# A change to a kernel

A Trainium2 kernel in raw Bass. Each change is traced through the code before it is run; then its result is given, and at the end why.

## The inputs

From the reference program:

~~~python
kernel_name = 'mk_conv_preact_d2_conv_nhwc128_r4_1607e8'
~~~

The reference program's inputs, by name, type and shape:

~~~text
x: float32 [1, 96, 96, 32]
L0_conv_mask: float32 [1, 96, 96]
L0_conv_ln_gamma: float32 [32]
L0_conv_ln_beta: float32 [32]
L0_conv_w_bias: float32 [4, 32]
L0_conv_wq: float32 [4, 32, 32]
L0_conv_wk: float32 [4, 32, 32]
L0_conv_wv: float32 [4, 32, 32]
L0_conv_wg: float32 [4, 32, 32]
L0_conv_bg: float32 [4, 32]
L0_conv_wo: float32 [32, 128]
L0_conv_bo: float32 [32]
L1_conv_mask: float32 [1, 96, 96]
L1_conv_ln_in_w: float32 [32]
L1_conv_ln_in_b: float32 [32]
L1_conv_a_g_w: float32 [32, 32]
L1_conv_a_g_b: float32 [32]
L1_conv_a_p_w: float32 [32, 32]
L1_conv_a_p_b: float32 [32]
L1_conv_b_g_w: float32 [32, 32]
L1_conv_b_g_b: float32 [32]
L1_conv_b_p_w: float32 [32, 32]
L1_conv_b_p_b: float32 [32]
L1_conv_g_w: float32 [32, 32]
L1_conv_g_b: float32 [32]
L1_conv_ln_out_w: float32 [32]
L1_conv_ln_out_b: float32 [32]
L1_conv_z_w: float32 [32, 32]
L1_conv_z_b: float32 [32]
~~~

## The kernel

This version passes the check below. Parts that the changes do not touch are left out, as marked.

~~~python
from contextlib import ExitStack
import concourse.bass as bass
from concourse import mybir
N = 96
C = 32
H = 4
HD = H * C
COPIES = 4
P = 128
TOKENS = N * N
GROUP = 4
BLOCKS = N // GROUP
GN = GROUP * N
CHUNKS = 4
CB = BLOCKS // CHUNKS
BODY = 8
PAIRS = N // 2
SLOTS = 3
U_SLOTS = 3
GATES = 3
VALUES = 2
PW = (GATES + VALUES) * C
BANK = 512
QUADS = BLOCKS // 4
TRIO = 3
SETS = BLOCKS // TRIO
MASKED = 3
TRI_BANKS = C // GROUP
FIRST_STACK = 4
POOL_QUADS = 2
PIECES = ((2, 3), (4, 5), (0, 1))
EPS = 1e-5
INF = 1e9
def triangle_kernel(nc, x, mask0, gamma0, beta0, w_bias, wq, wk, wv, wg, bg, wo, bo,
# ... lines 35 to 38 left out
    ALU = mybir.AluOpType
    ACT = mybir.ActivationFunctionType
    AX = mybir.AxisListType
    ctx = ExitStack()
    with ctx:
        def sb(name, shape, dt=f32):
            return ctx.enter_context(nc.sbuf_tensor(name, shape, dt))
        def sem(name):
            return ctx.enter_context(nc.semaphore(name))
        maps = sb("maps", [N, 3, BLOCKS, GROUP, C])
        xt = maps[:, 0]
        res = sb("res", [N, BLOCKS, GROUP, C])
        work = maps[:, 1]
        square = maps[:, 2]
        gate_sb = sb("gate_sb", [N, BLOCKS, GROUP, C])
        x_stack = sb("x_stack", [P, GROUP, BLOCKS, N], f32r)
        ident = sb("ident", [P, P])
# ... lines 56 to 70 left out
        wz_in = sb("wz_in", [C, C])
        bg_col = sb("bg_col", [HD, 1])
        bg_half = sb("bg_half", [HD, 1])
        bo_row = sb("bo_row", [N, C])
        norm_in = sb("norm_in", [6, C])
        norm_wide = sb("norm_wide", [6, C, GROUP])
        gb = sb("gb", [P, 6])
# ... lines 78 to 92 left out
        wo_t = sb("wo_t", [HD, C])
# ... lines 94 to 98 left out
        stat = sb("stat", [P, QUADS + 6])
# ... lines 100 to 112 left out
        o_sb = sb("o_sb", [HD, 2, GROUP, N])
        w_wide2 = g_sb.rearrange("p s f n -> p (s f n)")[0:C, 0:C * GROUP].rearrange("p (c f) -> p c f", f=GROUP)
        SHARED = max(3 * BLOCKS * N, 2 * C * N + BLOCKS * N)
        shared = sb("shared", [P, SHARED])
        x_t = shared[:, 0:BLOCKS * N].rearrange("p (b j) -> p b j", j=N)
        raw_t = x_t
        centered_t = shared[:, BLOCKS * N:2 * BLOCKS * N].rearrange("p (b j) -> p b j", j=N)
        squares_t = shared[:, 2 * BLOCKS * N:3 * BLOCKS * N].rearrange("p (b j) -> p b j", j=N)
        x_parts = shared[:, BLOCKS * N:3 * BLOCKS * N].rearrange("p (t b j) -> p t b j", t=2, j=N)
# ... lines 122 to 124 left out
        def by_blocks(v):
            return v.rearrange("j b f c -> j (b f c)").rearrange("j (b c f) -> j b c f", c=C, f=GROUP)
        def by_layer(v, layer):
            return v.rearrange("j b f c -> j b c f") if layer else by_blocks(v)
# ... lines 129 to 156 left out
        psum = ctx.enter_context(nc.psum_tensor("psum", [P, 8 * BANK], f32))
        banks = [psum[:, n * BANK:(n + 1) * BANK] for n in range(8)]
        bank_ug = banks[0]
        bank_o = banks[1]
# ... lines 161 to 164 left out
        x_loaded = [sem(f"x_loaded{f}") for f in range(GROUP)]
        mask_loaded = sem("mask_loaded")
        weights_loaded = sem("weights_loaded")
# ... lines 168 to 181 left out
        rows_split = sem("rows_split")
        mask_split = sem("mask_split")
        mask_spread = sem("mask_spread")
        biased = sem("biased")
        stacks_made = sem("stacks_made")
        raw_transposed = sem("raw_transposed")
        raw_copied = sem("raw_copied")
        chan_total = sem("chan_total")
        chan_mm = sem("chan_mm")
        mean_ready = sem("mean_ready")
        chan_centered = sem("chan_centered")
# ... lines 193 to 244 left out
        y_added = sem("y_added")
# ... lines 246 to 255 left out
        stored = sem("stored")
        def row(v):
            return v.rearrange("(o c) -> o c", o=1)
        def need(eng, s, value):
            if value > 0:
                eng.wait_ge(s, value)
        tri_weights = [a_g_w, b_g_w, g_w, a_p_w]
        tri_biases = [a_g_b, b_g_b, g_b, a_p_b, b_p_b, z_b]
        norm_rows = [gamma0, beta0, ln_in_w, ln_in_b, ln_out_w, ln_out_b]
        T_BEHIND, PV_BEHIND = 2, 3
        U_EARLY = 3
        U_BEFORE = 5
        O_AFTER, Y_AFTER = 4, 6
        STEPS = 2 * (BLOCKS - 1) + Y_AFTER + 1
        def live(k):
            return 0 <= k < PAIRS
        def uses(g):
            return g // 2 + 1
        BIAS_AFTER = 3
        RAW_EARLY = 4
        def raw_bank(q, layer):
            return (q + 4 * layer) % 8
        Z_AFTER = 5
        W_ALL = 3 * HD + H + 6 + C
        CONSTS = 4
        STAGED = 5
        ZEROED = 3
        WEIGHT_DMAS = 16 * (8 + len(norm_rows))
        WEIGHT2_DMAS = 16 * (3 + len(tri_weights) + len(tri_biases))
        def projection_bank(n, f):
            return banks[GROUP * (n % 2) + f]
        def projections(n, at):
            first = GROUP * (n % 2)
            outs = psum[0:N, first * BANK:(first + GROUP) * BANK].rearrange("p (f x) -> p f x", f=GROUP)[:, :, 0:TRIO * PW]
            return outs.rearrange("p f (b c) -> p f b c", b=TRIO)[:, :, :, at]
        def trio(n):
            return slice(TRIO * n, TRIO * n + TRIO)
        def z_bank(q):
            return banks[4 + q] if q < 4 else banks[q - 2]
        def store(eng, f, quads):
            at = slice(4 * quads[0], 4 * quads[-1] + 4)
            eng.dma_start(out[0, f * BLOCKS:(f + 1) * BLOCKS][at].rearrange("b j c -> j b c"),
                          square[:, at, f, :]).then_inc(stored, 16)
        inverse = tok[:, 3].rearrange("j b f -> j (b f)").rearrange("j (f b) -> j b f", f=GROUP)
        def scale_gates(eng, q):
            at = slice(4 * q, 4 * q + 4)
            return eng.tensor_tensor(gate_sb[:, at], gate_sb[:, at], inverse[:, at].unsqueeze(3).to_broadcast([N, 4, GROUP, C]),
                                     ALU.mult)
        def add_residual(eng, q):
            at = slice(4 * q, 4 * q + 4)
            return eng.tensor_tensor(square[:, at], square[:, at], res[:, at], ALU.add)
# ... lines 307 to 321 left out
            def stack(at, blocks, done):
                for k in range(COPIES):
                    sp.dma_start(x_stack[k:P:COPIES, :, at:at + blocks, :].bitcast(f32).rearrange("c f b j -> c f (b j)"),
                                 x_parts[:, k % 2, at:at + blocks, :].rearrange("p b j -> p (b j)")).then_inc(done, 16)
# ... lines 326 to 332 left out
            def stage(g):
                p = g % 2
                sp.dma_start(bias_lo[N:N + 2, p].bitcast(f32),
                             mask_flat[:, g:g + 1, :].to_broadcast([2 * GROUP, H, N])).then_inc(staged[p], 16)
                for t, split_done in enumerate((u_hi, u_lo)):
                    sp.wait_ge(split_done, g + 1)
                    for k in (2 * t, 2 * t + 1):
                        sp.dma_start(
                            u_st[k:P:COPIES, p].bitcast(f32).rearrange("c h f k -> c h (f k)"),
                            u_split[:, g % U_SLOTS, t].bitcast(f32)).then_inc(staged[p], 16)
# ... lines 343 to 365 left out
        def _(pool):
# ... lines 367 to 370 left out
            pool.wait_ge(mask_loaded, 16)
            pool.tensor_scalar(mask_v[:, :], mask_in[:, :], -1.0, INF, ALU.add, ALU.mult).then_inc(mask_split, 1)
            pool.wait_ge(mask_split, 1)
            pool.tensor_copy(mask_parts[:, 0].bitcast(f32r), mask_v[:, :]).then_inc(mask_split, 1)
# ... lines 375 to 380 left out
            for n, at in enumerate(zeros):
                pool.memset(at, 0.0).then_inc(zeroed, 1)
                pool.wait_ge(zeroed, n + 1)
            pool.wait_ge(weights_loaded, WEIGHT_DMAS)
            for to, w in ((wk_wide, wk_in.rearrange("d h c -> d (h c)")), (wv_wide, wv_in[:, :]), (wg_wide, wg_in[:, :])):
                rows, columns = w.shape
                pool.tensor_copy(to.rearrange("p (c k) -> p c k", k=COPIES),
                                 w.unsqueeze(2).to_broadcast([rows, columns, COPIES])).then_inc(copied_fourfold, 1)
            for f in range(GROUP):
                pool.wait_ge(x_loaded[f], 16)
            for n in range(CHUNKS):
                rows = slice(n * CB, (n + 1) * CB)
                pool.tensor_tensor(res[:, rows], xt[:, rows], bo_row[:, None, None, :].to_broadcast([N, CB, GROUP, C]),
                                   ALU.add).then_inc(biased, 1)
            def step_pool(k):
                if live(k - 1):
                    at = probs[:, (k - 1) % SLOTS]
                    rows = slice(2 * (k - 1) % BODY, 2 * (k - 1) % BODY + 2)
                    pool.wait_ge(rden_ready, k)
                    pool.tensor_tensor(at, at, rden[:, rows, :].unsqueeze(3).to_broadcast([N, 2, H, N]),
                                       ALU.mult).then_inc(probs_ready, 1)
                g = (k + U_BEFORE) // 2
                if k % 2 and U_EARLY <= g < BLOCKS:
                    pool.wait_ge(u_copied, g - U_EARLY + 1)
                    pool.wait_ge(staged[(g - U_SLOTS) % 2], 16 * STAGED * uses(g - U_SLOTS))
                    pool.tensor_copy(u_split[:, g % U_SLOTS, 0], u_full[:, :]).then_inc(u_hi, 1)
                    pool.wait_ge(u_hi, g + 1)
                    pool.tensor_tensor(u_split[:, g % U_SLOTS, 1], u_full[:, :], u_split[:, g % U_SLOTS, 0].bitcast(f32),
                                       ALU.subtract).then_inc(u_lo, 1)
# ... lines 410 to 420 left out
            def add_squares():
                for n in range(1, TRI_BANKS - 1):
                    pool.wait_ge(tri_squared, n + 1)
                    need(pool, squares_added, n - 1)
                    pool.tensor_tensor(square_parts, squares[:, 0] if n == 1 else square_parts, squares[:, n],
                                       ALU.add).then_inc(squares_added, 1)
            def finish_quads():
                pool.wait_ge(root_inverted, 1)
                for q in range(POOL_QUADS + 1, QUADS):
                    scale_gates(pool, q).then_inc(gates_scaled, 1)
                for q in range(POOL_QUADS):
                    pool.wait_ge(scaled_more, q + 1)
                    add_residual(pool, q).then_inc(out_more, 1)
# ... lines 434 to 436 left out
        def _(act):
            act.dma_start(mask_in[:, :], mask0[0]).then_inc(mask_loaded, 16)
            act.dma_start(wq_in[:, :, :], wq.rearrange("h d c -> d h c")).then_inc(weights_loaded, 16)
            act.dma_start(wk_in[:, :, :], wk.rearrange("h d c -> d h c")).then_inc(weights_loaded, 16)
            act.dma_start(wv_in[:, :], wv.rearrange("h d c -> (h d) c")).then_inc(weights_loaded, 16)
            act.dma_start(wg_in[:, :], wg.rearrange("h d c -> (h d) c")).then_inc(weights_loaded, 16)
            act.dma_start(wb_in[:, :], w_bias).then_inc(weights_loaded, 16)
            act.dma_start(wo_in[:, :], wo).then_inc(weights_loaded, 16)
            act.dma_start(bg_col[:, :], bg.rearrange("h (d o) -> (h d) o", o=1)).then_inc(weights_loaded, 16)
            act.dma_start(bo_row[:, :], row(bo).to_broadcast([N, C])).then_inc(weights_loaded, 16)
            def raw_copy(q, layer):
                act.wait_ge(raw_transposed, QUADS * layer + q + 1)
                act.activation(raw_t[:, 4 * q:4 * q + 4].rearrange("p b j -> p (b j)"),
                               banks[raw_bank(q, layer)][:, 0:GN], ACT.Copy,
                               accum_out=stat[:, q:q + 1]).then_inc(raw_copied, 1)
            def load_table(n, function):
                act.activation(table[:, n:n + 1], ident[0:1, 0:1], function)
            def norm_front(layer):
                for q in range(layer and RAW_EARLY, QUADS):
                    raw_copy(q, layer)
                if not layer:
                    first_weights()
                act.wait_ge(mean_ready, layer + 1)
                act.activation(squares_t, raw_t, ACT.Square, bias=stat[:, QUADS + 1:QUADS + 2],
                               accum_out=stat[:, QUADS + 2:QUADS + 3]).then_inc(chan_squared, 1)
                if not layer:
                    first_copies()
                act.wait_ge(var_ready, 2 * layer + 1)
                act.activation(stat[:, QUADS + 4:QUADS + 5], stat[:, QUADS + 3:QUADS + 4],
                               ACT.Sqrt).then_inc(root_ready, 1)
                for q in range(QUADS):
                    act.wait_ge(d_done, QUADS * layer + q + 1)
                    act.activation(work[:, 4 * q:4 * q + 4].rearrange("j b f c -> j (b f c)"),
                                   banks[q][0:N, :], ACT.Square).then_inc(d_squared, 1)
                    if not layer and q < GROUP:
                        second_diagonals(q)
                if layer:
                    act.wait_ge(z_prep_mm, 1)
                    act.activation(z_centered, bank_w[:, 0:HD], ACT.Copy)
                    act.activation(z_const, bank_w[0:N, HD:2 * HD], ACT.Copy).then_inc(z_prep_copied, 1)
                act.wait_ge(var_ready, 2 * layer + 2)
                act.activation(tok[:, 2], tok[:, 1], ACT.Sqrt).then_inc(root_ready, 1)
            def first_weights():
                act.wait_ge(weights_loaded, WEIGHT_DMAS)
                act.activation(wq_in[:, :, :], wq_in[:, :, :], ACT.Copy, scale=float(C) ** -0.5).then_inc(wq_scaled, 1)
                act.activation(w_wide[0:H], wb_in[:, :].unsqueeze(2).to_broadcast([H, C, GROUP]), ACT.Copy)
                act.activation(norm_wide[:, :, :], norm_in[:, :].unsqueeze(2).to_broadcast([6, C, GROUP]),
                               ACT.Copy).then_inc(widened, 1)
            def first_copies():
                act.wait_ge(prep_mm, 1)
                act.activation(w_all[:, :], bank_w[:, 0:W_ALL], ACT.Copy).then_inc(prep_copied, 1)
                act.wait_ge(weights2_loaded, WEIGHT2_DMAS)
                act.activation(w_wide2, wz_in[:, :].unsqueeze(2).to_broadcast([C, C, GROUP]),
                               ACT.Copy).then_inc(widened, 1)
            def second_diagonals(f):
                of = members[:, f:f + 1]
                act.wait_ge(prep2_mm, 1)
                act.activation(tri_z[:, f, :], bank_w[:, 0:C], ACT.Copy, scale=of)
                if f == GROUP - 1:
                    act.activation(mask1_t[:, :], bank_w[0:N, C:C + N], ACT.Copy).then_inc(prep2_copied, 1)
# ... lines 497 to 509 left out
            for b in range(QUADS + BIAS_AFTER):
# ... lines 511 to 514 left out
                if b >= BIAS_AFTER:
                    q = b - BIAS_AFTER
                    act.wait_ge(bias_mm, q + 1)
                    act.activation(bias_t[:, 4 * q:4 * q + 4, :].rearrange("p b j -> p (b j)"),
                                   banks[q][0:GROUP * H, 0:GN], ACT.Copy).then_inc(bias_copied, 1)
            def high_part(g):
                act.wait_ge(u_done, g + 1)
                act.activation(u_split[:, g, 0], bank_ug[:, 0:GN], ACT.Copy).then_inc(u_hi, 1)
            def step_act(k):
                if live(k):
# ... lines 525 to 532 left out
                if k % 2 == 0 and 0 <= k // 2 - 1 < BLOCKS:
                    gate_of(k // 2 - 1, (k // 2 - 1) % 2)
                for q in (2 * (k - PAIRS), 2 * (k - PAIRS) + 1):
                    if 0 <= q < RAW_EARLY:
                        raw_copy(q, 1)
            def gate_of(g, p):
                act.wait_ge(g_done, g + 1)
                act.activation(g_sb[:, p].rearrange("p i q -> p (i q)"), bank_ug[:, 0:GN], ACT.Tanh,
                               scale=0.5, bias=bg_half[:, 0:1]).then_inc(g_ready, 1)
            high_part(0)
            act.activation(bg_half[:, :], bg_col[:, :], ACT.Copy, scale=0.5)
# ... lines 544 to 546 left out
            act.activation(bias_lo[0:N, 1], bias_lo[0:N, 0, 0:1].bitcast(f32).to_broadcast([N, GROUP, H, N]),
                           ACT.Copy).then_inc(bias_copy, 1)
            high_part(2)
            for k in range(STEPS):
# ... lines 551 to 554 left out
            def zn_copy(q):
                act.wait_ge(transposed, QUADS + q + 1)
                act.activation(zn_t[:, 4 * q:4 * q + 4, :].rearrange("p b j -> p (b j)"), banks[6 + q % 2][:, 0:GN],
                               ACT.Identity, scale=w_all[:, PW:PW + 1], bias=w_all[:, PW + 1:PW + 2]).then_inc(zn_ready, 1)
# ... lines 559 to 594 left out
        def _(dve):
            chain = [0]
            def link(ins):
                chain[0] += 1
                ins.then_inc(dve_chain, 1)
                dve.wait_ge(dve_chain, chain[0])
            def split(dst, hi, src, lows):
                return dve.scalar_tensor_tensor(dst, hi.bitcast(f32), lows, src, ALU.mult, ALU.add)
# ... lines 603 to 607 left out
            dve.tensor_reduce(members[:, :], ident[:, :].rearrange("p (c f) -> p f c", f=GROUP), AX.X,
                              ALU.add).then_inc(consts_made, 1)
            dve.wait_ge(consts_made, 1)
            link(dve.tensor_scalar(lo_w[:, :], members[:, 2:3], members[:, 3:4], -1.0, ALU.add, ALU.mult))
# ... lines 612 to 614 left out
            dve.tensor_scalar(averaging[:, :, :], per_channel[:, None, :].to_broadcast([P, GROUP, C]), 1.0 / TOKENS,
                              None, ALU.mult).then_inc(consts_made, 1)
            dve.tensor_tensor(centering[:, :, :], ident[:, :].rearrange("p (f c) -> p c f", f=GROUP),
                              per_member[:, None, :].to_broadcast([P, C, GROUP]), ALU.subtract).then_inc(consts_made, 1)
            dve.tensor_scalar(lo_row[:, :], ident[0:2, 1:2], -1.0, None, ALU.mult)
            link(dve.memset(ident_r[N:P, :].bitcast(f32), 0.0))
            dve.memset(ident_r[N:N + 2, :].bitcast(f32), 1.0).then_inc(consts_made, 1)
            def norm_front(src, layer):
                def by_channel(n):
                    return stat[:, QUADS + n:QUADS + n + 1]
                dve.wait_ge(raw_copied, QUADS * (layer + 1))
                dve.tensor_reduce(by_channel(0), stat[:, 0:QUADS], AX.X, ALU.add).then_inc(chan_total, 1)
                dve.wait_ge(chan_mm, 2 * layer + 1)
                dve.tensor_scalar(by_channel(1), bank_stat[:, 0:1], -1.0, None, ALU.mult).then_inc(mean_ready, 1)
                dve.wait_ge(mean_ready, layer + 1)
                dve.tensor_scalar(centered_t, raw_t, by_channel(1), None, ALU.add).then_inc(chan_centered, 1)
                dve.wait_ge(chan_mm, 2 * layer + 2)
                dve.tensor_scalar(by_channel(3), bank_stat[:, 1:2], EPS, None, ALU.add).then_inc(var_ready, 1)
                dve.wait_ge(root_ready, 2 * layer + 1)
                link(dve.reciprocal(by_channel(5), by_channel(4)))
                scaled, unscaled = centering_r[:, :], centering[:, :, :]
                if layer:
                    scaled = scaled.rearrange("p (f c) -> p f c", f=GROUP)
                    unscaled = unscaled.rearrange("p c f -> p f c")
                else:
                    scaled = scaled.rearrange("p (c f) -> p c f", f=GROUP)
                dve.tensor_scalar(scaled, unscaled, by_channel(5), None, ALU.mult).then_inc(centering_ready, 1)
                if not layer:
                    weight_stacks()
                else:
                    z_preparation()
                for q in range(QUADS):
                    at = slice(4 * q, 4 * q + 4)
                    dve.wait_ge(d_squared, QUADS * layer + q + 1)
                    ins = dve.tensor_reduce(tok[:, 0, at], by_layer(work, layer)[:, at].rearrange("j b c f -> j b f c"),
                                            AX.X, ALU.add)
                link(ins)
                inverse_root(2 * layer + 1)
                for q in range(QUADS):
                    at = slice(4 * q, 4 * q + 4)
                    if layer:
                        dve.tensor_tensor(square[:, at],
                                          banks[q][0:N, :].rearrange("j (b f c) -> j b f c", c=C, f=GROUP),
                                          tok[:, 3, at].unsqueeze(3).to_broadcast([N, 4, GROUP, C]),
                                          ALU.mult).then_inc(normed, 1)
                    else:
                        dve.tensor_tensor(by_blocks(square)[:, at],
                                          banks[q][0:N, :].rearrange("j (b c f) -> j b c f", c=C, f=GROUP),
                                          tok[:, 3, at].unsqueeze(2).to_broadcast([N, 4, C, GROUP]),
                                          ALU.mult).then_inc(normed, 1)
            def inverse_root(before):
                dve.tensor_scalar(tok[:, 1], tok[:, 0], 1.0 / C, EPS, ALU.mult, ALU.add).then_inc(var_ready, 1)
                dve.wait_ge(root_ready, before + 1)
                link(dve.reciprocal(tok[:, 3], tok[:, 2]))
            def z_preparation():
                dve.scalar_tensor_tensor(z_centering.rearrange("p (c f) -> p c f", f=GROUP),
                                         members[:, None, :].to_broadcast([P, C, GROUP]), -1.0 / C,
                                         ident[:, :].rearrange("p (c f) -> p c f", f=GROUP), ALU.mult, ALU.add)
                dve.tensor_scalar(z_scaled, tri_z[:, :, :].rearrange("p f c -> p (f c)"), gb[:, 4:5], None, ALU.mult)
                dve.tensor_copy(beta_wide, gb[:, 5:6].to_broadcast([P, N])).then_inc(z_prepared, 1)
            def weight_stacks():
                dve.wait_ge(prep_copied, 1)
                link(dve.tensor_copy(w_hi[:, :], w_all[:, 0:3 * HD]))
                for n, dst in enumerate((wa_st, wv_st, wg_st)):
                    to = dst[:, :] if n else dst[:, :].rearrange("p (c h) -> p h c", h=H)
                    hi, w = (t[:, n * HD:(n + 1) * HD] for t in (w_hi, w_all))
                    if not n:
                        hi, w = (v.rearrange("p (h c) -> p h c", h=H) for v in (hi, w))
                    split(to, hi, w, lo_w[:, 0:1]).then_inc(stacks_made, 1)
            def chunk(n):
                return slice(n * CB, (n + 1) * CB)
            def gate_z(q):
                at = slice(4 * q, 4 * q + 4)
                dve.wait_ge(z_done, q + 1)
                return dve.tensor_tensor(square[:, at], z_bank(q)[0:N, :].rearrange("p (b f c) -> p b f c", f=GROUP, c=C),
                                         gate_sb[:, at], ALU.mult)
            def add_deviations(n):
                dve.wait_ge(deviated, n + 1)
                link(dve.tensor_tensor(sum_parts, deviations[:, 0] if n == 1 else sum_parts, deviations[:, n], ALU.add))
            def tri_statistics():
# ... lines 695 to 712 left out
                dve.tensor_scalar(tok[:, 1].rearrange("j b f -> j (b f)"), square_total, 1.0 / C, EPS,
                                  ALU.mult, ALU.add).then_inc(var_ready, 1)
                gate_z(0).then_inc(z_gated, 1)
                dve.wait_ge(root_ready, 5)
                dve.reciprocal(tok[:, 3], tok[:, 2]).then_inc(root_inverted, 1)
                dve.wait_ge(root_inverted, 1)
            norm_front(xt, 0)
            for b in range(QUADS):
                at = slice(4 * b, 4 * b + 4)
                dve.wait_ge(x_t_ready, b + 1)
# ... lines 723 to 728 left out
            def low_part(g):
                dve.wait_ge(u_hi, g + 1)
                dve.tensor_tensor(u_split[:, g, 1], bank_ug[:, 0:GN], u_split[:, g, 0].bitcast(f32),
                                  ALU.subtract).then_inc(u_lo, 1)
# ... lines 733 to 742 left out
            def rows_of(k):
                return slice(2 * k % BODY, 2 * k % BODY + 2)
            def minus_max(k):
                first = 4 + 2 * k % 4
                scores = psum[0:N, first * BANK:(first + 2) * BANK].rearrange("p (r x) -> p r x", r=2)[:, :, 0:H * N]
                dve.wait_ge(scores_done, 2 * k + 2)
                dve.tensor_reduce(neg_max[:, rows_of(k), :], scores.rearrange("p r (h k) -> p r h k", h=H),
                                  AX.X, ALU.max, negate=True).then_inc(max_ready, 1)
            def step_dve(k):
                if live(k + 1):
                    minus_max(k + 1)
                if live(k - 1):
                    dve.wait_ge(exp_done, 2 * k)
                    dve.reciprocal(rden[:, rows_of(k - 1), :], den[:, rows_of(k - 1), :]).then_inc(rden_ready, 1)
                j = k - T_BEHIND
                if live(j):
                    dve.wait_ge(t_done, j + 1)
                    need(dve, pv_done, j - 1)
                    dve.tensor_copy(turned[0:N, j % 2].rearrange("p r x -> p (r x)"),
                                    psum[0:N, 2 * BANK:4 * BANK]).then_inc(t_ready, 1)
                g = (k + U_BEFORE) // 2
                if k % 2 and U_EARLY <= g < BLOCKS:
                    dve.wait_ge(u_done, g + 1)
                    dve.wait_ge(u_lo, g)
                    dve.tensor_copy(u_full[:, :], bank_ug[:, 0:GN]).then_inc(u_copied, 1)
                y, g = (k - Y_AFTER) // 2, (k - O_AFTER) // 2
                if k % 2 == 0 and 0 <= y < BLOCKS:
                    dve.wait_ge(y_done, y + 1)
                if k % 2 == 0 and 0 <= g < BLOCKS:
                    dve.wait_ge(pv_done, 2 * g + 2)
                    dve.wait_ge(g_ready, g + 1)
                    dve.scalar_tensor_tensor(o_sb[:, g % 2].rearrange("p i q -> p (i q)"),
                                             g_sb[:, g % 2].rearrange("p i q -> p (i q)"), 1.0, bank_o[:, 0:GN],
                                             ALU.add, ALU.mult).then_inc(o_ready, 1)
                if k % 2 == 0 and 0 <= y < BLOCKS:
                    dve.wait_ge(biased, CHUNKS)
                    rows = res[:, y:y + 1].rearrange("p b f c -> p (b f c)")
                    dve.tensor_tensor(rows, bank_o[0:N, GN:BANK], rows, ALU.add).then_inc(y_added, 1)
            low_part(2)
            minus_max(0)
            for k in range(STEPS):
                step_dve(k)
            dve.wait_ge(y_added, BLOCKS)
            norm_front(res, 1)
            dve.wait_ge(prep2_copied, 1)
            mask_rows = mask1_t[:, :].rearrange("p (f b) -> p f b", f=GROUP)
            def mask_values(n):
                dve.wait_ge(proj_done, n + 1)
                need(dve, ab_ready, n + 1 - MASKED)
                dve.tensor_tensor(masked[n % MASKED], projections(n, slice(GATES * C, PW)),
                                  mask_rows[:, :, trio(n)].unsqueeze(3).to_broadcast([N, GROUP, TRIO, VALUES * C]),
                                  ALU.mult).then_inc(values_masked, 1)
# ... lines 795 to 812 left out
        def _(pe):
            pe.wait_ge(ident_made, 1)
            def fourfold(bank, at, w, moving):
                return pe.matmul(bank[:, at], w, moving, start=True, stop=True)
            def to_groups(at, w, moving):
                for f in range(GROUP):
                    mm = pe.matmul(bank_w[f * C:(f + 1) * C, at], w, moving, start=True, stop=True)
                return mm
            def wide(w):
                return w.rearrange("p c f -> p (c f)")
            def raw_transposes(src, q, layer):
                for n in range(4):
                    mm = pe.transpose(banks[raw_bank(q, layer)][:, n * N:(n + 1) * N],
                                      src[:, 4 * q + n].rearrange("j f c -> j (f c)"), ident[0:N, 0:N])
                mm.then_inc(raw_transposed, 1)
            def norm_front(src, layer):
                for q in range(layer and RAW_EARLY, QUADS):
                    raw_transposes(src, q, layer)
                mean = averaging[:, :, :].rearrange("p f c -> p (f c)")
                pe.wait_ge(chan_total, layer + 1)
                pe.matmul(bank_stat[:, 0:1], mean, stat[:, QUADS:QUADS + 1], start=True, stop=True).then_inc(chan_mm, 1)
                if not layer:
                    first_weights()
                pe.wait_ge(chan_squared, layer + 1)
                pe.matmul(bank_stat[:, 1:2], mean, stat[:, QUADS + 2:QUADS + 3],
                          start=True, stop=True).then_inc(chan_mm, 1)
                if not layer:
                    second_weights()
                pe.wait_ge(centering_ready, layer + 1)
                for q in range(QUADS):
                    for n in range(4):
                        mm = pe.matmul(banks[q][0:N, n * HD:(n + 1) * HD], centered_t[:, 4 * q + n, :],
                                       centering_r[:, :], start=True, stop=True)
                    mm.then_inc(d_done, 1)
                if layer:
                    pe.wait_ge(z_prepared, 1)
                    z_weights = tri_z[:, :, :].rearrange("p f c -> p (f c)")
                    pe.matmul(bank_w[:, 0:HD], z_centering, z_scaled, start=True, stop=True)
                    pe.matmul(bank_w[0:N, HD:2 * HD], ones_r[:, :],
                              tri_b[:, None, PW:PW + C].to_broadcast([P, GROUP, C]), start=True, stop=False)
                    pe.matmul(bank_w[0:N, HD:2 * HD], beta_wide, z_weights, start=False, stop=True).then_inc(z_prep_mm, 1)
            def block_transposes(q, layer, read):
                pe.wait_ge(normed, QUADS * layer + q + 1)
                need(pe, read, q - 1)
                if layer and q == 1:
                    pe.wait_ge(z_prep_copied, 1)
                for n in range(4):
                    src = (square[:, 4 * q + n].rearrange("p f c -> p (f c)") if layer else
                           by_blocks(square)[:, 4 * q + n].rearrange("p c f -> p (c f)"))
                    mm = pe.transpose(banks[6 + q % 2][:, n * N:(n + 1) * N], src, ident[0:N, 0:N])
                mm.then_inc(transposed, 1)
            def first_weights():
                pe.wait_ge(weights_loaded, WEIGHT_DMAS)
                pe.wait_ge(wq_scaled, 1)
                pe.wait_ge(copied_fourfold, 3)
                for h in range(H):
                    fourfold(bank_w, slice(h * C, (h + 1) * C), wk_wide[:, h * HD:(h + 1) * HD], wq_in[:, h, :])
                fourfold(bank_w, slice(HD, 2 * HD), wv_wide, ident[:, :])
                fourfold(bank_w, slice(2 * HD, 3 * HD), wg_wide, ident[:, :])
                pe.wait_ge(widened, 1)
                pe.transpose(bank_w[:, 3 * HD:3 * HD + H], wide(w_wide[0:H]), ident[0:H, 0:H])
                pe.transpose(bank_w[:, 3 * HD + H:3 * HD + H + 6], wide(norm_wide[:, :, :]), ident[0:6, 0:6])
                pe.transpose(bank_w[:, 3 * HD + H + 6:W_ALL], wo_in[:, :], ident[0:C, 0:C]).then_inc(prep_mm, 1)
            def second_weights():
                pe.wait_ge(prep_copied, 1)
                pe.wait_ge(widened, 2)
                pe.transpose(bank_w[:, 0:C], wide(w_wide2), ident[0:C, 0:C])
                pe.transpose(bank_w[0:N, C:C + N], mask1_in[:, :], ident[0:N, 0:N]).then_inc(prep2_mm, 1)
            pe.wait_ge(consts_made, CONSTS)
            for f in range(GROUP):
                pe.wait_ge(x_loaded[f], 16)
            norm_front(xt, 0)
            pe.wait_ge(prep2_copied, 1)
            to_groups(slice(0, HD), tri_in[:, :], ident[:, :])
            to_groups(slice(HD, PW), tri_in2[:, :], ident[0:C, 0:C])
            to_groups(slice(PW, PW + 2), norm_in[:, :], ident[0:6, 2:4]).then_inc(tri_stack_mm, 1)
            pe.wait_ge(tri_stack_copied, 1)
            for b in range(QUADS + BIAS_AFTER - 1):
# ... lines 891 to 900 left out
            def x_block(g):
                return x_stack[:, :, g:g + 1, :].rearrange("p f b j -> p f (b j)")
            def u_projection(g):
                need(pe, u_lo, min(g, U_EARLY))
                need(pe, u_copied, g - U_EARLY)
                need(pe, g_ready, g - U_EARLY)
                pe.matmul(bank_ug[:, 0:GN], wa_st[:, :], x_block(g), start=True, stop=True).then_inc(u_done, 1)
            def scores_of(r):
                g, i = r // GROUP, r % GROUP
                p = g % 2
                if i == 0:
                    pe.wait_ge(staged[p], 16 * STAGED * uses(g))
                need(pe, exp_done, r - 3)
                scores = bank_s[r % 4][0:N, 0:H * N]
                pe.matmul(scores, x_stack[:, i, g, :], u_st[:, p, :, i, :], start=True, stop=False)
                pe.matmul(scores, ident_r[:, :], bias_hi[:, :, :].rearrange("p h k -> p (h k)"),
                          start=False, stop=False)
                pe.matmul(scores, ident_r[:, :], bias_lo[:, p, i].rearrange("p h k -> p (h k)"),
                          start=False, stop=True).then_inc(scores_done, 1)
            def step_pe(k):
                for r in (2 * k + 2, 2 * k + 3):
                    if r < N:
                        scores_of(r)
                    elif r < N + RAW_EARLY:
                        pe.wait_ge(exp_done, r - 3)
                        pe.wait_ge(y_added, 4 * (r - N) + 4)
                        raw_transposes(res, r - N, 1)
                g = (k + U_BEFORE) // 2
                if k % 2 and U_EARLY <= g < BLOCKS:
                    if g >= FIRST_STACK:
                        pe.wait_ge(stacked_more, 16 * COPIES * ((g - FIRST_STACK) // 2 + 1))
                    u_projection(g)
                g = k // 2 - 1
                if k % 2 == 0 and 0 <= g < BLOCKS:
                    need(pe, u_copied, min(g + 1, BLOCKS - U_EARLY))
                    need(pe, g_ready, g)
                    pe.matmul(bank_ug[:, 0:GN], wg_st[:, :], x_block(g), start=True, stop=True).then_inc(g_done, 1)
                j = k - T_BEHIND
                if live(j):
                    need(pe, t_ready, j)
                    for n in range(2):
                        g, i = (2 * j + n) // GROUP, (2 * j + n) % GROUP
                        pe.matmul(bank_t[n][0:N, GN:BANK], x_stack[:, i, g, :], wv_st[:, :], start=True, stop=True)
                    pe.wait_ge(probs_ready, j + 1)
                    for n in range(2):
                        for h in range(H):
                            mm = pe.transpose(bank_t[n][0:N, h * N:(h + 1) * N], probs[:, j % SLOTS, n, h, :], ident[0:N, 0:N])
                    mm.then_inc(t_done, 1)
                j = k - PV_BEHIND
                if live(j):
                    pe.wait_ge(t_ready, j + 1)
                    if j % 2 == 0:
                        need(pe, o_ready, j // 2)
                        need(pe, y_added, j // 2 - 1)
                    for n in range(2):
                        i = (2 * j + n) % GROUP
                        for h in range(H):
                            mm = pe.matmul(bank_o[h * C:(h + 1) * C, i * N:(i + 1) * N],
                                           turned[:, j % 2, n, GN + h * C:GN + (h + 1) * C],
                                           turned[:, j % 2, n, h * N:(h + 1) * N], start=True, stop=True)
                    mm.then_inc(pv_done, 1)
                y = (k - Y_AFTER) // 2
                if k % 2 == 0 and 0 <= y < BLOCKS:
                    pe.wait_ge(o_ready, y + 1)
                    need(pe, y_added, y)
                    for i in range(GROUP):
                        mm = pe.matmul(bank_o[0:N, GN + i * C:GN + (i + 1) * C], o_sb[:, y % 2, i, :], wo_t[:, :],
                                       start=True, stop=True)
                    mm.then_inc(y_done, 1)
            pe.wait_ge(stacked, 16 * COPIES)
            pe.wait_ge(stacks_made, 3)
# ... lines 972 to 980 left out
            pe.wait_ge(bias_copy, 1)
            for k in range(STEPS):
                step_pe(k)
            pe.wait_ge(y_added, BLOCKS)
            norm_front(res, 1)
            def project(n):
                need(pe, gates_ready, 2 * (n - 1))
                for f in range(GROUP):
                    pe.matmul(projection_bank(n, f)[0:N, 0:TRIO * PW], ones_r[:, :],
                              tri_b[:, None, 0:PW].to_broadcast([P, TRIO, PW]), start=True, stop=False)
                for b in range(TRIO):
                    for f in range(GROUP):
                        at = slice(f * C, (f + 1) * C)
                        mm = pe.matmul(projection_bank(n, f)[0:N, b * PW:(b + 1) * PW], zn_t[at, TRIO * n + b, :],
                                       w_all[at, 0:PW], start=False, stop=b == TRIO - 1)
                mm.then_inc(proj_done, 1)
            for q in range(QUADS):
                block_transposes(q, 1, zn_ready)
            for n in range(SETS):
                if n < 2:
                    pe.wait_ge(normed, 2 * QUADS)
                    pe.wait_ge(zn_ready, QUADS if n else 1)
                project(n)
            pe.wait_ge(gates_ready, 2 * SETS)
# ... lines 1005 to 1027 left out
_INS = ["x", "L0_conv_mask", "L0_conv_ln_gamma", "L0_conv_ln_beta", "L0_conv_w_bias", "L0_conv_wq",
# ... lines 1029 to 1032 left out
def kernel(**inputs):
# ... lines 1034 to 1039 left out
    for name in _INS:
        a = _np.ascontiguousarray(inputs[name])
        arrays[f"in_{name}"] = a
        args.append(nc.dram_tensor(f"in_{name}", a.shape, _mybir.dt.from_np(a.dtype), kind="ExternalInput").ap())
    args.append(nc.dram_tensor("out_y", inputs["x"].shape, _mybir.dt.float32, kind="ExternalOutput").ap())
# ... lines 1045 to 1048 left out
~~~

## The check

Each version is built for the chip and then run in the instruction-level simulator with its race detector on. The run must end, and the outputs must be finite and agree with the reference within bounds. A version can fail by a data race, a semaphore race, a deadlock, NaN or inf, wrong values, a read of memory that it has not written, or a refusal by the build. The simulator fills memory that was never written with NaN and refuses most reads of bytes that still belong to an earlier tile. The race detector takes semaphore waits and drains, with what follows from them, as order. Queue order serves between TensorE's matmuls and transposes, except in the row-tile case below; on another engine it does not order a compute instruction's write after an earlier compute instruction's read, whatever the distance. It also counts as data races, when nothing orders them, two engines on one PSUM bank and 32-partition quadrant, reads included; two matmuls from different row tiles of one tiling mode into one bank and quadrant; and two Pool instructions in which different Q7 cores both read or both write the same 16 partitions, the cores being counted from each operand's start partition. A wait on an engine's compute instruction covers its earlier compute instructions. Most reads of SBUF or PSUM bytes last written under another tensor's name are refused, padding included.

## Change 1, to the kernel above

~~~diff
--- before.py
+++ after.py
@@ -47,7 +47,9 @@
             return ctx.enter_context(nc.semaphore(name))
         maps = sb("maps", [N, 3, BLOCKS, GROUP, C])
         xt = maps[:, 0]
-        res = sb("res", [N, BLOCKS, GROUP, C])
+        res_memory = sb("res_memory", [P, BLOCKS * HD])
+        res = res_memory[0:N].rearrange("j (b f c) -> j b f c", f=GROUP, c=C)
+        input_t = res_memory[:, BLOCKS * (HD - N):].rearrange("p (b j) -> p b j", j=N)
         work = maps[:, 1]
         square = maps[:, 2]
         gate_sb = sb("gate_sb", [N, BLOCKS, GROUP, C])
@@ -71,7 +73,8 @@
         wz_in = sb("wz_in", [C, C])
         bg_col = sb("bg_col", [HD, 1])
         bg_half = sb("bg_half", [HD, 1])
-        bo_row = sb("bo_row", [N, C])
+        bo_col = sb("bo_col", [HD, 1])
+        token_sums = sb("token_sums", [HD, BLOCKS])
         norm_in = sb("norm_in", [6, C])
         norm_wide = sb("norm_wide", [6, C, GROUP])
         gb = sb("gb", [P, 6])
@@ -115,7 +118,7 @@
         SHARED = max(3 * BLOCKS * N, 2 * C * N + BLOCKS * N)
         shared = sb("shared", [P, SHARED])
         x_t = shared[:, 0:BLOCKS * N].rearrange("p (b j) -> p b j", j=N)
-        raw_t = x_t
+        raw_t = (input_t, x_t)
         centered_t = shared[:, BLOCKS * N:2 * BLOCKS * N].rearrange("p (b j) -> p b j", j=N)
         squares_t = shared[:, 2 * BLOCKS * N:3 * BLOCKS * N].rearrange("p (b j) -> p b j", j=N)
         x_parts = shared[:, BLOCKS * N:3 * BLOCKS * N].rearrange("p (t b j) -> p t b j", t=2, j=N)
@@ -182,7 +185,8 @@
         rows_split = sem("rows_split")
         mask_split = sem("mask_split")
         mask_spread = sem("mask_spread")
-        biased = sem("biased")
+        sums_ready = sem("sums_ready")
+        res_copied = sem("res_copied")
         stacks_made = sem("stacks_made")
         raw_transposed = sem("raw_transposed")
         raw_copied = sem("raw_copied")
@@ -272,15 +276,16 @@
         def uses(g):
             return g // 2 + 1
         BIAS_AFTER = 3
-        RAW_EARLY = 4
-        def raw_bank(q, layer):
-            return (q + 4 * layer) % 8
+        RES_EARLY = 4
+        RES_BANKS = 4
+        def res_bank(q):
+            return 4 + q % RES_BANKS
         Z_AFTER = 5
         W_ALL = 3 * HD + H + 6 + C
         CONSTS = 4
         STAGED = 5
         ZEROED = 3
-        WEIGHT_DMAS = 16 * (8 + len(norm_rows))
+        WEIGHT_DMAS = 16 * (7 + GROUP + len(norm_rows))
         WEIGHT2_DMAS = 16 * (3 + len(tri_weights) + len(tri_biases))
         def projection_bank(n, f):
             return banks[GROUP * (n % 2) + f]
@@ -386,12 +391,6 @@
                 rows, columns = w.shape
                 pool.tensor_copy(to.rearrange("p (c k) -> p c k", k=COPIES),
                                  w.unsqueeze(2).to_broadcast([rows, columns, COPIES])).then_inc(copied_fourfold, 1)
-            for f in range(GROUP):
-                pool.wait_ge(x_loaded[f], 16)
-            for n in range(CHUNKS):
-                rows = slice(n * CB, (n + 1) * CB)
-                pool.tensor_tensor(res[:, rows], xt[:, rows], bo_row[:, None, None, :].to_broadcast([N, CB, GROUP, C]),
-                                   ALU.add).then_inc(biased, 1)
             def step_pool(k):
                 if live(k - 1):
                     at = probs[:, (k - 1) % SLOTS]
@@ -443,27 +442,35 @@
             act.dma_start(wb_in[:, :], w_bias).then_inc(weights_loaded, 16)
             act.dma_start(wo_in[:, :], wo).then_inc(weights_loaded, 16)
             act.dma_start(bg_col[:, :], bg.rearrange("h (d o) -> (h d) o", o=1)).then_inc(weights_loaded, 16)
-            act.dma_start(bo_row[:, :], row(bo).to_broadcast([N, C])).then_inc(weights_loaded, 16)
-            def raw_copy(q, layer):
-                act.wait_ge(raw_transposed, QUADS * layer + q + 1)
-                act.activation(raw_t[:, 4 * q:4 * q + 4].rearrange("p b j -> p (b j)"),
-                               banks[raw_bank(q, layer)][:, 0:GN], ACT.Copy,
+            for f in range(GROUP):
+                act.dma_start(bo_col[f * C:(f + 1) * C, :], bo.rearrange("(c o) -> c o", o=1)).then_inc(weights_loaded, 16)
+            def raw_copy(q):
+                act.wait_ge(raw_transposed, q + 1)
+                act.activation(input_t[:, 4 * q:4 * q + 4].rearrange("p b j -> p (b j)"),
+                               banks[q][:, 0:GN], ACT.Copy,
                                accum_out=stat[:, q:q + 1]).then_inc(raw_copied, 1)
+            def res_copy(q):
+                act.wait_ge(raw_transposed, QUADS + q + 1)
+                act.activation(res[:, 4 * q:4 * q + 4].rearrange("j b f c -> j (b f c)"), banks[res_bank(q)][0:N, :],
+                               ACT.Copy).then_inc(res_copied, 1)
             def load_table(n, function):
                 act.activation(table[:, n:n + 1], ident[0:1, 0:1], function)
             def norm_front(layer):
-                for q in range(layer and RAW_EARLY, QUADS):
-                    raw_copy(q, layer)
                 if not layer:
+                    for q in range(QUADS):
+                        raw_copy(q)
                     first_weights()
                 act.wait_ge(mean_ready, layer + 1)
-                act.activation(squares_t, raw_t, ACT.Square, bias=stat[:, QUADS + 1:QUADS + 2],
+                act.activation(squares_t, raw_t[layer], ACT.Square, bias=stat[:, QUADS + 1:QUADS + 2],
                                accum_out=stat[:, QUADS + 2:QUADS + 3]).then_inc(chan_squared, 1)
                 if not layer:
                     first_copies()
                 act.wait_ge(var_ready, 2 * layer + 1)
                 act.activation(stat[:, QUADS + 4:QUADS + 5], stat[:, QUADS + 3:QUADS + 4],
                                ACT.Sqrt).then_inc(root_ready, 1)
+                if layer:
+                    for q in range(RES_EARLY, QUADS):
+                        res_copy(q)
                 for q in range(QUADS):
                     act.wait_ge(d_done, QUADS * layer + q + 1)
                     act.activation(work[:, 4 * q:4 * q + 4].rearrange("j b f c -> j (b f c)"),
@@ -533,8 +540,8 @@
                 if k % 2 == 0 and 0 <= k // 2 - 1 < BLOCKS:
                     gate_of(k // 2 - 1, (k // 2 - 1) % 2)
                 for q in (2 * (k - PAIRS), 2 * (k - PAIRS) + 1):
-                    if 0 <= q < RAW_EARLY:
-                        raw_copy(q, 1)
+                    if 0 <= q < RES_EARLY:
+                        res_copy(q)
             def gate_of(g, p):
                 act.wait_ge(g_done, g + 1)
                 act.activation(g_sb[:, p].rearrange("p i q -> p (i q)"), bank_ug[:, 0:GN], ACT.Tanh,
@@ -619,15 +626,19 @@
             dve.tensor_scalar(lo_row[:, :], ident[0:2, 1:2], -1.0, None, ALU.mult)
             link(dve.memset(ident_r[N:P, :].bitcast(f32), 0.0))
             dve.memset(ident_r[N:N + 2, :].bitcast(f32), 1.0).then_inc(consts_made, 1)
-            def norm_front(src, layer):
+            def norm_front(layer):
                 def by_channel(n):
                     return stat[:, QUADS + n:QUADS + n + 1]
-                dve.wait_ge(raw_copied, QUADS * (layer + 1))
-                dve.tensor_reduce(by_channel(0), stat[:, 0:QUADS], AX.X, ALU.add).then_inc(chan_total, 1)
+                if layer:
+                    dve.wait_ge(sums_ready, BLOCKS)
+                else:
+                    dve.wait_ge(raw_copied, QUADS)
+                sums = token_sums[:, :] if layer else stat[:, 0:QUADS]
+                dve.tensor_reduce(by_channel(0), sums, AX.X, ALU.add).then_inc(chan_total, 1)
                 dve.wait_ge(chan_mm, 2 * layer + 1)
                 dve.tensor_scalar(by_channel(1), bank_stat[:, 0:1], -1.0, None, ALU.mult).then_inc(mean_ready, 1)
                 dve.wait_ge(mean_ready, layer + 1)
-                dve.tensor_scalar(centered_t, raw_t, by_channel(1), None, ALU.add).then_inc(chan_centered, 1)
+                dve.tensor_scalar(centered_t, raw_t[layer], by_channel(1), None, ALU.add).then_inc(chan_centered, 1)
                 dve.wait_ge(chan_mm, 2 * layer + 2)
                 dve.tensor_scalar(by_channel(3), bank_stat[:, 1:2], EPS, None, ALU.add).then_inc(var_ready, 1)
                 dve.wait_ge(root_ready, 2 * layer + 1)
@@ -716,7 +727,7 @@
                 dve.wait_ge(root_ready, 5)
                 dve.reciprocal(tok[:, 3], tok[:, 2]).then_inc(root_inverted, 1)
                 dve.wait_ge(root_inverted, 1)
-            norm_front(xt, 0)
+            norm_front(0)
             for b in range(QUADS):
                 at = slice(4 * b, 4 * b + 4)
                 dve.wait_ge(x_t_ready, b + 1)
@@ -775,15 +786,13 @@
                                              g_sb[:, g % 2].rearrange("p i q -> p (i q)"), 1.0, bank_o[:, 0:GN],
                                              ALU.add, ALU.mult).then_inc(o_ready, 1)
                 if k % 2 == 0 and 0 <= y < BLOCKS:
-                    dve.wait_ge(biased, CHUNKS)
-                    rows = res[:, y:y + 1].rearrange("p b f c -> p (b f c)")
-                    dve.tensor_tensor(rows, bank_o[0:N, GN:BANK], rows, ALU.add).then_inc(y_added, 1)
+                    dve.scalar_tensor_tensor(x_t[:, y, :], bank_o[:, GN:GN + N], bo_col[:, 0:1], input_t[:, y, :],
+                                             ALU.add, ALU.add, accum_out=token_sums[:, y:y + 1]).then_inc(y_added, 1)
             low_part(2)
             minus_max(0)
             for k in range(STEPS):
                 step_dve(k)
-            dve.wait_ge(y_added, BLOCKS)
-            norm_front(res, 1)
+            norm_front(1)
             dve.wait_ge(prep2_copied, 1)
             mask_rows = mask1_t[:, :].rearrange("p (f b) -> p f b", f=GROUP)
             def mask_values(n):
@@ -820,19 +829,28 @@
                 return mm
             def wide(w):
                 return w.rearrange("p c f -> p (c f)")
-            def raw_transposes(src, q, layer):
+            def raw_transposes(q):
                 for n in range(4):
-                    mm = pe.transpose(banks[raw_bank(q, layer)][:, n * N:(n + 1) * N],
-                                      src[:, 4 * q + n].rearrange("j f c -> j (f c)"), ident[0:N, 0:N])
+                    mm = pe.transpose(banks[q][:, n * N:(n + 1) * N],
+                                      xt[:, 4 * q + n].rearrange("j f c -> j (f c)"), ident[0:N, 0:N])
                 mm.then_inc(raw_transposed, 1)
-            def norm_front(src, layer):
-                for q in range(layer and RAW_EARLY, QUADS):
-                    raw_transposes(src, q, layer)
+            def res_transposes(q):
+                need(pe, res_copied, q + 1 - RES_BANKS)
+                for n in range(4):
+                    mm = pe.transpose(banks[res_bank(q)][0:N, n * HD:(n + 1) * HD], x_t[:, 4 * q + n, :], ident[:, :])
+                mm.then_inc(raw_transposed, 1)
+            def norm_front(layer):
+                if not layer:
+                    for q in range(QUADS):
+                        raw_transposes(q)
                 mean = averaging[:, :, :].rearrange("p f c -> p (f c)")
                 pe.wait_ge(chan_total, layer + 1)
                 pe.matmul(bank_stat[:, 0:1], mean, stat[:, QUADS:QUADS + 1], start=True, stop=True).then_inc(chan_mm, 1)
                 if not layer:
                     first_weights()
+                else:
+                    for q in range(RES_EARLY, QUADS):
+                        res_transposes(q)
                 pe.wait_ge(chan_squared, layer + 1)
                 pe.matmul(bank_stat[:, 1:2], mean, stat[:, QUADS + 2:QUADS + 3],
                           start=True, stop=True).then_inc(chan_mm, 1)
@@ -840,6 +858,8 @@
                     second_weights()
                 pe.wait_ge(centering_ready, layer + 1)
                 for q in range(QUADS):
+                    if layer and q in (res_bank(n) for n in range(RES_EARLY, QUADS)):
+                        pe.wait_ge(res_copied, QUADS)
                     for n in range(4):
                         mm = pe.matmul(banks[q][0:N, n * HD:(n + 1) * HD], centered_t[:, 4 * q + n, :],
                                        centering_r[:, :], start=True, stop=True)
@@ -881,7 +901,7 @@
             pe.wait_ge(consts_made, CONSTS)
             for f in range(GROUP):
                 pe.wait_ge(x_loaded[f], 16)
-            norm_front(xt, 0)
+            norm_front(0)
             pe.wait_ge(prep2_copied, 1)
             to_groups(slice(0, HD), tri_in[:, :], ident[:, :])
             to_groups(slice(HD, PW), tri_in2[:, :], ident[0:C, 0:C])
@@ -921,10 +941,10 @@
                 for r in (2 * k + 2, 2 * k + 3):
                     if r < N:
                         scores_of(r)
-                    elif r < N + RAW_EARLY:
+                    elif r < N + RES_EARLY:
                         pe.wait_ge(exp_done, r - 3)
                         pe.wait_ge(y_added, 4 * (r - N) + 4)
-                        raw_transposes(res, r - N, 1)
+                        res_transposes(r - N)
                 g = (k + U_BEFORE) // 2
                 if k % 2 and U_EARLY <= g < BLOCKS:
                     if g >= FIRST_STACK:
@@ -964,7 +984,7 @@
                     pe.wait_ge(o_ready, y + 1)
                     need(pe, y_added, y)
                     for i in range(GROUP):
-                        mm = pe.matmul(bank_o[0:N, GN + i * C:GN + (i + 1) * C], o_sb[:, y % 2, i, :], wo_t[:, :],
+                        mm = pe.matmul(bank_o[i * C:(i + 1) * C, GN:GN + N], wo_t[:, :], o_sb[:, y % 2, i, :],
                                        start=True, stop=True)
                     mm.then_inc(y_done, 1)
             pe.wait_ge(stacked, 16 * COPIES)
@@ -981,8 +1001,7 @@
             pe.wait_ge(bias_copy, 1)
             for k in range(STEPS):
                 step_pe(k)
-            pe.wait_ge(y_added, BLOCKS)
-            norm_front(res, 1)
+            norm_front(1)
             def project(n):
                 need(pe, gates_ready, 2 * (n - 1))
                 for f in range(GROUP):
~~~

### Trace

1. Hunks in order.
 - `res` becomes a view of `res_memory` [128, 3072]; `input_t` is its columns 768 to 3071.
 - `bo_row` becomes `bo_col` [128, 1]; `token_sums` [128, 24] is new.
 - `raw_t` becomes the pair (`input_t`, `x_t`).
 - Semaphore `biased` goes; `sums_ready` and `res_copied` come.
 - `raw_bank` becomes `res_bank`, 4 + q % 4; `WEIGHT_DMAS` becomes 16 * (7 + 4 + 6).
 - Pool loses the bias add and its `x_loaded` waits.
 - Activation: four `bo_col` loads, `raw_copy(q)` into `input_t`, `res_copy(q)` into `res`, a new layer 1 order, and the tail of `step_act`.
 - Vector: `norm_front(layer)` waits on `sums_ready` in layer 1; the y addition writes `x_t` and `token_sums`; the trailing `y_added` wait goes.
 - TensorE: `res_transposes`, a wait on `res_copied` before some deviation matmuls, the y matmul transposed into `bank_o[i*C:(i+1)*C, GN:GN+N]`, and the trailing `y_added` wait goes.

2. Space and views. BLOCKS * (HD - N) = 24 * 32 = 768, and 3072 - 768 = 2304 = 24 * 96, so `input_t` fits exactly. `res` keeps 12288 bytes per partition. `bo_row` drops 128 bytes, while `bo_col` and `token_sums` add 100. No growth arises.

3. Weight count. The queue issues wq, wk, wv, wg, wb, wo and bg, which is 7, then 4 for `bo_col`, with 6 norm rows counted as before. The constant matches. Vector reads `bo_col` with no wait of its own on `weights_loaded`. Does another wait cover it? Activation's `first_weights` waits for the full count and then increments `wq_scaled`; TensorE waits on that before `prep_mm`, Activation then raises `prep_copied`, and Vector waits on it in `weight_stacks`. The load is ordered.

4. Who writes `input_t` before its readers? `raw_copy(q)` for q = 0 to 5 fills blocks 0 to 23, and Vector waits `raw_copied` at 6 before `chan_total`. The Square on Activation follows `mean_ready`, which descends from that wait. All 128 partitions are written, from `banks[q][:, 0:GN]`. Initialisation is covered.

5. Does `res_copy(q)` overwrite residual inputs still to be read? It writes columns 512q to 512q + 511.
 - q = 0 ends at 512, below 768.
 - q = 1 ends at 1024, 256 columns into `input_t`, so blocks 0 to 2; the transpose waited for `y_added` at 8.
 - q = 3 ends at 2048, 1280 columns in, blocks 0 to 13; the wait is 16.
 - q = 4 reaches blocks up to 18 and q = 5 up to 23; both transposes stand after `pe.wait_ge(chan_total, 2)`, which Vector could raise only after all 24 additions.
 Activation then waits on `raw_transposed` at QUADS + q + 1. The aliasing itself is ordered.

6. The y addition. The matmul now has K = 128, output partitions 32i to 32i + 31 and columns 384 to 479, within the 512-column bank. For f = i it yields `wo_t.T @ o_sb[:, y % 2, i]`, channels on partitions, the layout of `x_t`. All four have the same row tile. `scalar_tensor_tensor` has one PSUM tensor, one SBUF tensor and a pointer scalar, all starting at partition 0, so the two-PSUM-input rule is not met.

7. Quadrant 3 of `bank_o` is newly written by y. Could it meet the o product's read? At even k Vector waits `y_done` at y + 1 before reading `bank_o`. At k = 6 this is 1, for y = 0, before the g = 1 product. The next pv group, j = 4 at k = 7, needs `o_ready` 2 and `y_added` 1. At k = 52, y = 23 is the last and STEPS = 53 includes it. The bank is serialised.

8. Early transposes. k = 47 gives r = 96 and 97, q = 0 and 1, with `y_added` waits 4 and 8. k = 48 gives q = 2 and 3, with 12 and 16. By Vector's k = 46, y = 20 is done, so 21 increments can arrive. `exp_done` at r - 3 = 93 releases bank 4, last holding score row 92. `step_act` is partly left out, but its printed tail handles q = 0 to 3. These proceed without a circular wait.

9. Entry to layer 1 on Vector. The printed lines are `if layer:` `dve.wait_ge(sums_ready, BLOCKS)`, a wait for 24. Which instruction increments `sums_ready`? The hunks name it twice: the allocation `sums_ready = sem("sums_ready")` and this wait. The y addition, which produces `token_sums`, ends in `.then_inc(y_added, 1)` and nothing more. The new `res_copy` increments `res_copied`; `raw_copy` increments `raw_copied`; the transposes increment `raw_transposed`.

10. Could an omitted line increment it? Omitted lines are untouched by the change, and the name does not exist in the earlier kernel, which had `biased` at that place. An untouched line naming `sums_ready` would have failed there. So the semaphore stays at 0, and 0 never reaches 24.

11. Propagation. Vector stops before `dve.tensor_reduce(by_channel(0), sums, ...)`, so `chan_total` stays at 1. TensorE, having finished its steps, stops at `pe.wait_ge(chan_total, 2)`. Activation stops at `act.wait_ge(mean_ready, 2)`. Nothing on another engine can supply the missing count. This matches the Trainium skill's page on debugging hangs, which names unsatisfiable semaphore waits as a usual cause.

12. Remaining place. In layer 1 the mean matmul writes `bank_stat` without waiting for `res_copy(2)` or `res_copy(3)`, which read banks 6 and 7. The definition of `bank_stat` is left out; if it is one of those, a bank conflict is possible. That matmul sits behind `chan_total` at 2, which is never reached, so it cannot be met first.

13. Another candidate is the earlier start of writes to `x_t`, from k = 6 instead of k = 48. Its readers after the first norm are partly left out, and the printed Vector loop on `x_t_ready` stands earlier on the same engine. No printed line shows an unordered reader.

14. Weighing: the wait on `sums_ready` fails on every schedule, after all attention steps and before any layer 1 statistics. The possible `bank_stat` conflict lies behind it. The forecast is a hang.

Verdict before the run: it deadlocks (chance of passing: 2 in 100).

### Result

The version deadlocked.

~~~text
DeadlockException: Deadlock detected!
simulate(): machine quiescent with 64 timeline(s) still parked — deadlock:
  core 0 I-1280: parked on SemWait { wait: SyncWait { sync_type: semaphore, id: 130, ant_name: Some("mean_ready"), wait_mode: sem_ge_imm, wait_value: Some(2), wait_reg: None }, receive_overhead_ns: 8 }
  core 0 I-2056: parked on SemWait { wait: SyncWait { sync_type: semaphore, id: 123, ant_name: Some("sums_ready"), wait_mode: sem_ge_imm, wait_value: Some(24), wait_reg: None }, receive_overhead_ns: 7 }
[cut]
~~~

## Trying a fix

Step 9 found this: `sums_ready` is parked at 24, and its `mean_ready` at 2 follows as step 11 says. The count should come from `y_added`, whose instruction writes `token_sums`. The repair also orders step 12's likely `bank_stat` conflict. The message is cut.

~~~diff
--- before.py
+++ after.py
@@ -186,5 +186,4 @@
         mask_split = sem("mask_split")
         mask_spread = sem("mask_spread")
-        sums_ready = sem("sums_ready")
         res_copied = sem("res_copied")
         stacks_made = sem("stacks_made")
@@ -631,5 +630,5 @@
                     return stat[:, QUADS + n:QUADS + n + 1]
                 if layer:
-                    dve.wait_ge(sums_ready, BLOCKS)
+                    dve.wait_ge(y_added, BLOCKS)
                 else:
                     dve.wait_ge(raw_copied, QUADS)
@@ -846,4 +845,6 @@
                 mean = averaging[:, :, :].rearrange("p f c -> p (f c)")
                 pe.wait_ge(chan_total, layer + 1)
+                if layer:
+                    pe.wait_ge(res_copied, RES_EARLY)
                 pe.matmul(bank_stat[:, 0:1], mean, stat[:, QUADS:QUADS + 1], start=True, stop=True).then_inc(chan_mm, 1)
                 if not layer:
~~~

All 24 additions increment `y_added`, so the Vector wait ends and orders `token_sums` before its reduction. Activation makes its first four residual copies in `step_act`, before `mean_ready` 2, so the new TensorE wait closes no cycle and keeps the mean matmul off banks still being read. The remaining risk is the accumulator output's behaviour in `scalar_tensor_tensor`, or an unprinted reader of `x_t` that the earlier writes now meet. Neither shows in the printed lines. Chance of passing: 77 in 100.

The patched version passed the check.

The pass confirms that `y_added` at 24 is enough order for `token_sums` and that the wait on `res_copied` closes no cycle; the patched version was not run on a chip. The patch cures the deadlock and keeps the change. The wait on `res_copied` was not tested alone and rests on the left-out definition of `bank_stat`, so the suspected conflict is not proven. It gives up the overlap of the mean matmul with `res_copy(0)` to `res_copy(3)`.

## Why change 1 failed

The deciding rule comes from the code: a wait for at least a count needs increments that reach its value. Before the change the layer 1 wait was on `raw_copied` at 12, and each `raw_copy` both wrote its sum into `stat` and incremented that semaphore. The same wait kept the mean matmul behind all copies out of the transpose banks.

A chip would hang too (not run).

The trace in hindsight. The forecast was right, and steps 9 and 10 decided it. Step 12 rested on the left-out definition of `bank_stat`. The patched version adds `pe.wait_ge(res_copied, RES_EARLY)` before that matmul, so the four early copies are ordered before it; that the conflict was real is likely, not run. Step 8 leaned on a partly left-out `step_act`, and step 13 on left-out `x_t` readers. The pass of the patched version raises no objection to either in the simulator.

To carry over. When a change moves a reduction to a new producer and introduces a semaphore for it, find the increment on that producer, or on a later instruction whose completion covers it, and count it up to the waited value. Where the new name cannot occur in unchanged lines, the diff alone settles this.
